# A change to a kernel

A Trainium2 kernel in raw Bass. Each change is traced through the code before it is run; then its result is given, and at the end why.

## The inputs

From the reference program:

~~~python
kernel_name = 'mk_gnn_preln_d1_gnn_r8_0395eb'
_drawn_inputs = setup_inputs
def setup_inputs(seed: int=0):
    np.random.seed(seed)
    _w = jnp.asarray
    def _rec_inputs():
        import jax
        import jax.numpy as jnp
        _gk = jax.random.key(seed)
        x = -0.000202 + 1 * jax.random.normal(jax.random.fold_in(_gk, 1), (12500, 64), jnp.float32)
        src = jax.random.randint(jax.random.fold_in(_gk, 2), (400000,), 0, 12500, jnp.int32)
        dst = jax.random.randint(jax.random.fold_in(_gk, 3), (400000,), 0, 12500, jnp.int32)
        _o = jnp.argsort(dst, stable=True)
        src = src[_o]
        dst = dst[_o]
        edge_attr_64 = -5.16925e-05 + 1.00005 * jax.random.normal(jax.random.fold_in(_gk, 12), (400000, 64), jnp.float32)
        return (x, src, dst, edge_attr_64)
    x, src, dst, edge_attr_64 = _rec_inputs()
    def _L0_gnn_setup():
        import jax, jax.numpy as jnp
        import numpy as np
        N_NODES = 12500
        N_EDGES = 200000
        N_GRAPHS = 256
        NODE = 64
        EDGE = 64
        GLOB = 64
        HID = 64
        def _lin_init(key, fan_in, fan_out):
            kw, kb = jax.random.split(key)
            bound = 1.0 / np.sqrt(fan_in)
            W = jax.random.uniform(kw, (fan_in, fan_out), minval=-bound, maxval=bound, dtype=jnp.float32)
            b = jax.random.uniform(kb, (fan_out,), minval=-bound, maxval=bound, dtype=jnp.float32)
            return (W, b)
        key = jax.random.key(seed)
        ks = jax.random.split(key, 9)
        x = jax.random.normal(ks[0], (N_NODES, NODE), dtype=jnp.float32)
        edge_index = jax.random.randint(ks[1], (2, N_EDGES), 0, N_NODES, dtype=jnp.int32)
        edge_attr = jax.random.normal(ks[2], (N_EDGES, EDGE), dtype=jnp.float32)
        u = jax.random.normal(ks[3], (N_GRAPHS, GLOB), dtype=jnp.float32)
        batch = jnp.sort(jax.random.randint(ks[4], (N_NODES,), 0, N_GRAPHS, dtype=jnp.int32))
        W1a, b1a = _lin_init(ks[5], NODE + EDGE, HID)
        W1b, b1b = _lin_init(ks[6], HID, HID)
        W2a, b2a = _lin_init(ks[7], NODE + HID + GLOB, HID)
        W2b, b2b = _lin_init(ks[8], HID, NODE)
        return {'x': x, 'edge_index': edge_index, 'edge_attr': edge_attr, 'u': u, 'batch': batch, 'W1a': W1a, 'b1a': b1a, 'W1b': W1b, 'b1b': b1b, 'W2a': W2a, 'b2a': b2a, 'W2b': W2b, 'b2b': b2b}
    _L0_gnn_all = _L0_gnn_setup()
    _L0_gnn_in = {k: v for k, v in _L0_gnn_all.items() if k in ('u', 'W1a', 'b1a', 'W1b', 'b1b', 'W2a', 'b2a', 'W2b', 'b2b')}
    del _L0_gnn_all
    return {'x': x, 'src': src, 'dst': dst, 'edge_attr_64': edge_attr_64, 'L0_gnn_u': _L0_gnn_in['u'], 'L0_gnn_W1a': _L0_gnn_in['W1a'], 'L0_gnn_b1a': _L0_gnn_in['b1a'], 'L0_gnn_W1b': _L0_gnn_in['W1b'], 'L0_gnn_b1b': _L0_gnn_in['b1b'], 'L0_gnn_W2a': _L0_gnn_in['W2a'], 'L0_gnn_b2a': _L0_gnn_in['b2a'], 'L0_gnn_W2b': _L0_gnn_in['W2b'], 'L0_gnn_b2b': _L0_gnn_in['b2b']}
def setup_inputs(seed=0):
    import zlib
    import numpy as np
    out = dict(_drawn_inputs(seed))
    spreads = {}
    factors = {'edge_attr_64': 5.505, 'L0_gnn_b1a': 8.0, 'L0_gnn_b1b': 4.402}
    for name, (base, spread) in spreads.items():
        noise = np.random.default_rng([zlib.crc32(name.encode()), seed]).standard_normal(out[name].shape)
        drawn = base * np.exp(spread * noise) if base else spread * noise
        out[name] = jnp.asarray(drawn.astype(out[name].dtype))
    for name, factor in factors.items():
        out[name] = (out[name] * factor).astype(out[name].dtype)
    return out
~~~

## The kernel

This version passes the check below. Parts that the changes do not touch are left out, as marked.

~~~python
from contextlib import ExitStack
import numpy as np
import concourse.bass as bass
from concourse import mybir
from concourse.alu_op_type import AluOpType as ALU
F32 = mybir.dt.float32
I32 = mybir.dt.int32
ACT = mybir.ActivationFunctionType
AX = mybir.AxisListType
ALPHA = 1.6732632423543772
LAM = 1.0507009873554805
EPS = 1e-5
D = 64
NODES = 12500
NP, NT = 125, 100
SPLIT = 112
EDGES = 400000
TILE = 128
TILES = EDGES // TILE
GT = 5
CG = 5
CHUNK_TILES = GT * CG
CHUNKS = TILES // CHUNK_TILES
GROUPS = TILES // GT
CE = CHUNK_TILES * TILE
RAW = 2
RING = 2 * CG
WIN = 32
WIDE = 512
WIDES = -(-NODES // WIDE)
ACC_COLS = WIDES * WIDE
BANK = 512
LN_TILES = (12, 20, 24, 24, 20)
assert sum(LN_TILES) == NT
RAW_TILES = (24, 16, 10)
assert sum(RAW_TILES) == RAW * CHUNK_TILES
LT = max(LN_TILES + RAW_TILES)
LCHUNKS = len(LN_TILES)
QT = 4
NODE_Y = 128
LEFT_TILES = ((2, 4), (4, 4))
LEFT = len(LEFT_TILES) * TILE
ROWS = 48
ROWS_AT = LEFT - TILE
DVE_COLS = range(0, 112)
ACT_COLS = [e for e in range(LEFT) if e not in DVE_COLS and e not in range(ROWS_AT, ROWS_AT + ROWS)]
DVE_TURNS = (24, 24, 24, 24, 16)
ACT_TURNS = (24, 16, 16, 16, 24)
assert sum(DVE_TURNS) == len(DVE_COLS) and sum(ACT_TURNS) == len(ACT_COLS)
U16 = mybir.dt.uint16
ROUND = 8388608.0
M = NODES // CHUNKS
GATHERS = [GT - sum(g == q for g, _ in LEFT_TILES) for q in range(CG)]
LAST_GATHERS = GATHERS[CG - 1]
assert M * CHUNKS == NODES and M <= 128
def build(nc, x, src_t, src_left, dst_t, dst_first, edge_t, u0, W1a, b1a, W1bT, b1b, W2a, b2a, W2b, b2b, out):
    P_dram = nc.dram_tensor("message_table", (NODES, D), F32, kind="Internal").ap()
    pair_dram = nc.dram_tensor("pair_of", (CHUNKS, LEFT), U16, kind="Internal").ap()
    half_dram = nc.dram_tensor("half_of", (2, CHUNKS, LEFT), F32, kind="Internal").ap()
    h_dram = nc.dram_tensor("normed", (NODES, D), F32, kind="Internal").ap()
    with ExitStack() as ctx:
        def sb(name, shape, dt=F32):
            return ctx.enter_context(nc.sbuf_tensor(name, shape, dt))
        def sem(name):
            return ctx.enter_context(nc.semaphore(name))
        x_sb = sb("x_sb", [128, NT * D])
        raw = sb("raw", [128, RAW * CHUNK_TILES, D])
        sq = sb("sq", [128, 2, LT, D])
        G = sb("G", [128, RING, GT * D])
        P_st = G[:, :, :].rearrange("p s d -> p (s d)")[0:NP, 0:2 * LT * D].rearrange("p (b t d) -> p b t d", b=2, d=D)
        pairs = sb("pairs", [128, NODES // 2])
        hT = sb("hT", [128, 2, QT // 2 * 128])
        stat = sb("stat", [128, 2, 4, LT])
        acc = sb("acc", [128, ACC_COLS])
        dstl = sb("dstl", [128, TILES])
        base_i = sb("base_i", [128, GROUPS], I32)
        due_i = sb("due_i", [128, CHUNKS], I32)
        ea = [sb(f"ea{b}", [128, CE]) for b in range(2)]
        idx = [sb(f"idx{b}", [128, CHUNK_TILES], I32) for b in range(2)]
        Z = sb("Z", [128, 2, GT * D])
        E = sb("E", [128, 2, GT * D])
        S = sb("S", [128, CG, GT, D + 1])
        hot = sb("hot", [128, CG, GT, WIN])
        iota_i = sb("iota_i", [128, WIN], I32)
        W_dup = sb("W_dup", [128, D])
        cols = sb("cols", [128, 2, LEFT])
        half = sb("half", [128, 2, LEFT])
        pair = [sb(f"pair{b}", [1, LEFT], U16) for b in range(2)]
        row = [sb(f"row{b}", [1, ROWS], U16) for b in range(2)]
        mid = sb("mid", [128, 1])
        ident = sb("ident", [128, 128])
        ln_alpha = sb("ln_alpha", [128, 1])
# ... lines 93 to 124 left out
        far = x_sb[:, 0:TILES]
        iota = x_sb[:, TILES + GROUPS:TILES + GROUPS + WIDE]
        wide_i = x_sb[:, TILES + GROUPS + WIDE:TILES + GROUPS + 2 * WIDE].bitcast(I32)
        left = hot[0:CHUNKS, 0:2, :, :].rearrange("p q t w -> p (q t w)")[:, 0:LEFT // 2].bitcast(U16)
        pair_of = hot[0:CHUNKS, 2:4, :, :].rearrange("p q t w -> p (q t w)")[:, 0:LEFT // 2].bitcast(U16)
        whole = Z[0:CHUNKS, 0, 0:LEFT]
        odd = Z[0:CHUNKS, 1, 0:LEFT]
        even = E[0:CHUNKS, 0, 0:LEFT]
        late_mask = x_sb[:, TILES:TILES + GROUPS]
        ps = ctx.enter_context(nc.psum_tensor("ps", [128, 8, BANK], F32))
        def z_ps(par):
            return ps[:, par, 0:GT * D]
        def relu_ps(par):
            return ps[:, 6 + par, 0:GT * D]
        def agg_ps(par):
            return ps[0:D + 1, 2 + par, 0:WIN]
        u_ps = ps[0:D + 1, 7, 0:D]
        wm_ps = ps[0:D + 1, 7, D:2 * D]
        wo_ps = ps[0:D + 1, 7, 2 * D:3 * D]
        out_ps = ps[0:1, 4, NODE_Y:NODE_Y + 1]
        iota_ps = ps[:, 5, 0:WIN]
        cols_ps = ps[:, 5, BANK - len(DVE_COLS):BANK]
        due_ps = ps[:, 5, WIN + 2 * LT:WIN + 2 * LT + CHUNKS]
        def mean_ps(k):
            return ps[0:ln_chunks[k][0], 5, WIN + (k % 2) * LT:WIN + (k % 2) * LT + ln_chunks[k][2]]
        def base_ps(g0, g1):
            return ps[:, 4 if g0 == 0 else 6, 0:g1 - g0]
# ... lines 152 to 167 left out
        acc_clear = sem("acc_clear")
        dve_self = sem("dve_self")
# ... lines 170 to 189 left out
        left_out = sem("left_out")
# ... lines 191 to 194 left out
        blank_ok = sem("blank_ok")
        cols_step = sem("cols_step")
        dve_filled = sem("dve_filled")
        dve_cols = sem("dve_cols")
        act_cols = sem("act_cols")
        mask_ok = sem("mask_ok")
        flag_ok = sem("flag_ok")
        ea_in = [sem(f"ea_in{b}") for b in range(2)]
# ... lines 203 to 212 left out
        acc_ok = sem("acc_ok")
# ... lines 214 to 248 left out
        h_v = h_dram.rearrange("(p t) d -> p (t d)", t=NT)
        N_W = 13 * 16
        PARTS = ((0, SPLIT), (SPLIT, NP))
        def runs(wanted):
            found = []
            for e in wanted:
                if found and found[-1][0] + found[-1][1] == e and found[-1][1] < 16:
                    found[-1][1] += 1
                else:
                    found.append([e, 1])
            return found
# ... lines 260 to 265 left out
        for k, (_, _, n, _) in enumerate(ln_chunks):
# ... lines 267 to 269 left out
        CLEARS = 6
        def pair_cols(k, t0, nt):
            first = (sum(LN_TILES[:k]) + t0) // 2
            return pairs[:, :].rearrange("q (p t) -> q t p", t=NT // 2)[:, first:first + nt // 2, :]
        def load_x(eng, chunks):
            for k in chunks:
                for a, b in PARTS:
                    eng.dma_start(x_sb[a:b, ln_cols[k]], x_v[a:b, ln_cols[k]]).then_inc(x_in[k], 16)
        block = ctx.enter_context(nc.Block())
        @block.sync
        def _(sp):
            def load_idx(c, par):
                sp.dma_start(idx[par][:, :], src_t[:, bass.ds(c * CHUNK_TILES, CHUNK_TILES)]).then_inc(idx_in[par], 16)
            def load_edges(c, par):
                sp.dma_start(ea[par][0:D, :], edge_t[bass.ds(c, 1), :, :].rearrange("c d e -> (c d) e")
                             ).then_inc(ea_in[par], 16)
            def load_nodes(m, par, signal):
                for j, t in enumerate((h_dram, x)):
                    sp.dma_start(hx[:, par, j, :], t[bass.ds(m * M, M), :]).then_inc(signal, 16)
            def load_lists(c, par):
                sp.dma_start(pair[par][:, :], pair_dram[bass.ds(c, 1), :]).then_inc(list_in[par], 16)
                for j in range(2):
                    sp.dma_start(half[j * D:(j + 1) * D, par, :], half_dram[j, bass.ds(c, 1), :].broadcast_to((D, LEFT))
                                 ).then_inc(list_in[par], 16)
            def load_row_list(c, par):
                sp.dma_start(row[par][:, :], src_left[bass.ds(c, 1), ROWS_AT:ROWS_AT + ROWS]).then_inc(row_list_in[par], 16)
            def fetch_rows(par):
                s = par * CG + LEFT_TILES[-1][0]
                t = LEFT_TILES[-1][1]
                for r0 in range(0, ROWS, 16):
                    _, listed = nc.values_load_multi_w_load_instructions(
                        row[par][0:1, r0:r0 + 16], [mybir.EngineType.SP], min_val=0, max_val=NODES - 1,
                        skip_runtime_bounds_check_because="src holds rows of x")
                    for r, value in enumerate(listed):
                        sp.dma_start(G[r0 + r:r0 + r + 1, s, t * D:(t + 1) * D], P_dram[bass.ds(value, 1), :]
                                     ).then_inc(row_in[par], 16)
            load_idx(0, 0)
            sp.dma_start(left, src_left).then_inc(left_in, 16)
            load_idx(1, 1)
            load_x(sp, range(2, LCHUNKS))
# ... lines 310 to 338 left out
            def step(c, par, n, lists, waits=True, next_idx=True, next_lists=True, next_rows=True):
                sp.wait_ge(z_ok, (c - 1) * CG)
                load_edges(c, par)
                if waits:
                    sp.wait_ge(nd.o, c - 2)
                load_nodes(c - 2, par, hx_in[par])
                if next_lists:
                    if waits:
                        sp.wait_ge(dve_cols, c - 2)
                        sp.wait_ge(act_cols, c - 2)
                        sp.sem_inc(rows_step, 1)
                    load_lists(c + 1, 1 - par)
                if next_idx:
                    if waits:
                        sp.wait_ge(g_in[(1 - par) * CG + CG - 1], n * (16 * LAST_GATHERS))
                        sp.sem_inc(rows_step, 1)
                    load_idx(c + 1, 1 - par)
                sp.wait_ge(row_list_in[par], lists * 16)
                sp.sem_inc(rows_step, 1)
                if waits:
                    sp.wait_ge(zg_ok, c * CG + (LEFT_TILES[-1][0] + 1 - RING))
                    sp.sem_inc(rows_step, 1)
                fetch_rows(par)
                if next_rows:
                    load_row_list(c + 2, par)
# ... lines 364 to 370 left out
            load_lists(2, 0)
            sp.wait_ge(blank_ok, 2 * len(LEFT_TILES) + 2)
            step(2, 0, 0, 1, waits=False, next_idx=False)
            sp.wait_ge(g_in[CG - 1], 16 * LAST_GATHERS)
            load_idx(4, 0)
            sp.wait_ge(dve_cols, 1)
            sp.wait_ge(act_cols, 1)
            step(3, 1, 0, 1, waits=False, next_idx=False)
            with sp.Fori(0, (CHUNKS - 7) // 2) as i:
                step(i * 2 + 4, 0, i + 1, i + 2)
# ... lines 381 to 405 left out
            def gather(dst_rows, table, par, tile, signal):
                pool.indirect_dma_start(dst_rows, None, table,
                                        bass.IndirectOffsetOnAxis(idx[par][:, tile:tile + 1], 0)).then_inc(signal, 16)
# ... lines 409 to 447 left out
        def _(act):
# ... lines 449 to 454 left out
            def square(k):
                rows, tiles, n, _ = ln_chunks[k]
                act.wait_ge(xc_ok, k + 1)
                if k >= 2:
                    act.wait_ge(var_ok, k - 1)
                nc.scalar.activation(sq[0:rows, k % 2, 0:n, :], tiles, ACT.Square).then_inc(sq_ok, 1)
            def deviation(k):
                rows, _, n, _ = ln_chunks[k]
                act.wait_ge(var_ok, k + 1)
                nc.scalar.activation(stat[0:rows, k % 2, 2, 0:n], stat[0:rows, k % 2, 1, 0:n], ACT.Sqrt, bias=eps[0:rows, :],
                                     scale=1.0 / D).then_inc(std_ok, 1)
# ... lines 466 to 475 left out
            def copy_p(n):
                k, t0, nt = units[n]
                rows, tiles, _, gathered = ln_chunks[k]
                to = tiles if gathered else P_st[:, k % 2, :, :]
                if not gathered and k >= 2 and t0 == 0:
                    act.wait_ge(p_out[k % 2], 32 * (k // 2))
                act.wait_ge(p_ps_ok, n + 1)
                nc.scalar.copy(to[:, t0:t0 + nt, :], ps[0:rows, 2 + n % 2, 0:nt * D].rearrange("p (t d) -> p t d", d=D)
                               ).then_inc(p_copied, 1)
            cleared = 0
            def clear_part():
                nonlocal cleared
                end = ACC_COLS if cleared == CLEARS - 1 else (cleared + 1) * (ACC_COLS // CLEARS)
                start = cleared * (ACC_COLS // CLEARS)
                nc.scalar.copy(acc[:, start:end], zero[:, :].broadcast_to((128, end - start))).then_inc(acc_clear, 1)
                cleared += 1
# ... lines 492 to 521 left out
            for par in range(2):
                for q, t in LEFT_TILES:
                    nc.scalar.copy(G[:, par * CG + q, t * D:(t + 1) * D], zero[:, :].broadcast_to((128, D))).then_inc(blank_ok, 1)
                nc.scalar.copy(cols[:, par, ROWS_AT:ROWS_AT + ROWS], zero[:, :].broadcast_to((128, ROWS))).then_inc(blank_ok, 1)
            turn = [None]
            def fill(par, q):
                at = sum(ACT_TURNS[:q])
                wanted = ACT_COLS[at:at + ACT_TURNS[q]]
                for e0, n in runs(wanted):
                    _, listed = nc.values_load_multi_w_load_instructions(
                        pair[par][0:1, e0:e0 + n], [mybir.EngineType.Activation], min_val=0, max_val=NODES // 2 - 1,
                        skip_runtime_bounds_check_because="half of a row of x")
                    for e, value in zip(range(e0, e0 + n), listed):
                        last = nc.scalar.mul(cols[:, par, e:e + 1], pairs[:, bass.ds(value, 1)], half[:, par, e:e + 1])
                if q == CG - 1:
                    last.then_inc(act_cols, 1)
            def exp_relu(c, par, q, first=False, fills=True):
                slot = (par + q) % 2
                act.wait_ge(zg_ok, c * CG + (q + 1))
                if not (first and q < 2):
                    act.wait_ge(s_ok, c * CG + (q - 1))
                if fills and q == 0:
                    act.wait_ge(list_in[1 - par], 48 if isinstance(c, int) else (turn[0] + (1 + par)) * 48)
                nc.scalar.activation(E[:, slot, :], Z[:, slot, :], ACT.Exp, bias=ln_alpha[:, :])
                nc.scalar.activation(relu_ps(slot), Z[:, slot, :], ACT.Relu).then_inc(er_ok, 1)
                if fills:
                    fill(1 - par, q)
            def node_hT(m, w):
                act.wait_ge(w.hT_ps, m + 1)
                nc.scalar.copy(nhT[0:D, :], ps[0:D, 4, 0:M]).then_inc(w.hT, 1)
            def node_exp(m, w):
                act.wait_ge(w.y1, m + 1)
                nc.scalar.activation(y_exp[:, :], y[:, :], ACT.Exp, bias=ln_alpha[0:M, :])
                nc.scalar.activation(y_relu_ps, y[:, :], ACT.Relu).then_inc(w.er, 1)
            def node_vT(m, w):
                act.wait_ge(w.vT_ps, m + 1)
                nc.scalar.copy(nvT[0:D, :], ps[0:D, 4, 0:M]).then_inc(w.vT, 1)
            def node_store(m, par, w, signal):
                act.wait_ge(w.o, m + 2)
                act.dma_start(out[bass.ds(m * M, M), :], o_st[:, par, :]).then_inc(signal, 16)
            def chunk(c, par, fills=True):
                m = c - 2
                exp_relu(c, par, 0, fills=fills)
                node_hT(m, nd)
                exp_relu(c, par, 1, fills=fills)
                exp_relu(c, par, 2, fills=fills)
                node_exp(m, nd)
                exp_relu(c, par, 3, fills=fills)
                node_vT(m, nd)
                exp_relu(c, par, 4, fills=fills)
                node_store(m, par, nd, o_out[par])
# ... lines 573 to 590 left out
            def node_tile(m, par, w, signal, early=False):
                if not early:
                    node_hT(m, w)
                node_exp(m, w)
                node_vT(m, w)
                node_store(m, par, w, signal)
# ... lines 597 to 605 left out
        def _(dve):
            HALF = (CHUNKS - 3) // 4
            steps = {dve_self: 0, slow_self: 0}
            def link(ins, s=dve_self):
                steps[s] += 1
                ins.then_inc(s, 1)
                dve.wait_ge(s, steps[s])
            def over_tiles(col, rows, n):
                return col.rearrange("p (t o) -> p t o", o=1).broadcast_to((rows, n, D))
# ... lines 615 to 630 left out
            def centre(k):
                rows, h, n, gathered = ln_chunks[k]
                if gathered:
                    dve.wait_ge(raw_in[k - LCHUNKS], 16 * n)
                else:
                    dve.wait_ge(x_in[k], 32)
                st = stat[0:rows, k % 2, :, 0:n]
                link(nc.vector.tensor_reduce(out=st[:, 0, :], in_=h, op=ALU.add, axis=AX.X))
                link(nc.vector.tensor_scalar(mean_ps(k), st[:, 0, :], -1.0 / D, None, ALU.mult))
                nc.vector.tensor_tensor(h, h, over_tiles(mean_ps(k), rows, n), ALU.add).then_inc(xc_ok, 1)
            def variance(k):
                rows, _, n, _ = ln_chunks[k]
                dve.wait_ge(sq_ok, k + 1)
                nc.vector.tensor_reduce(out=stat[0:rows, k % 2, 1, 0:n], in_=sq[0:rows, k % 2, 0:n, :], op=ALU.add,
                                        axis=AX.X).then_inc(var_ok, 1)
            def normalise(k):
                rows, h, n, _ = ln_chunks[k]
                st = stat[0:rows, k % 2, :, 0:n]
                dve.wait_ge(std_ok, k + 1)
                link(nc.vector.reciprocal(mean_ps(k), st[:, 2, :]))
                nc.vector.scalar_tensor_tensor(out=h, in0=h, scalar=0.0, in1=over_tiles(mean_ps(k), rows, n),
                                               op0=ALU.max, op1=ALU.mult).then_inc(h_ok, 1)
            def ones_row(b):
                nc.vector.memset(ea[b][D:D + 1, :], 1.0).then_inc(ones_ok, 1)
            def prepare_weights():
                link(nc.vector.tensor_reduce(out=rs[:, 0:1], in_=W1bT_s[:, :], op=ALU.add, axis=AX.X))
                nc.vector.scalar_tensor_tensor(out=L_mean[:, D:D + 1], in0=rs[:, 0:1], scalar=-ALPHA * LAM,
                                               in1=b1b_s[:, :], op0=ALU.mult, op1=ALU.add)
                nc.vector.tensor_scalar(L_mean[:, 0:D], W1bT_s[:, :], LAM, None, ALU.mult)
                nc.vector.tensor_scalar(W_out[0:D, :], W2b_s[:, :], LAM, None, ALU.mult).then_inc(wprep_ok, 1)
            def finish_weights():
                dve.wait_ge(small_ok, 3)
                nc.vector.tensor_copy(W_mean[:, 0:D], wm_ps)
                nc.vector.scalar_tensor_tensor(out=W_out[D:D + 1, :], in0=wo_ps[D:D + 1, :], scalar=-ALPHA * LAM,
                                               in1=W_out[D:D + 1, :], op0=ALU.mult, op1=ALU.add)
                nc.vector.tensor_tensor(W_h[D:D + 1, :], W_h[D:D + 1, :], u_ps[D:D + 1, :], ALU.add).then_inc(wprep_ok, 1)
            last = len(ln_chunks) - 1
            def pairs_and_halves():
                dve.wait_ge(left_in, 16)
                link(nc.vector.tensor_scalar(whole, left, 0.5, -0.25, ALU.mult, ALU.add))
                link(nc.vector.tensor_scalar(whole, whole, ROUND, None, ALU.add))
                link(nc.vector.tensor_scalar(whole, whole, -ROUND, None, ALU.add))
                nc.vector.tensor_copy(pair_of, whole)
                link(nc.vector.scalar_tensor_tensor(out=odd, in0=whole, scalar=-2.0, in1=left, op0=ALU.mult, op1=ALU.add))
                nc.vector.tensor_scalar(even, odd, -1.0, 1.0, ALU.mult, ALU.add).then_inc(left_ok, 1)
            centre(0)
            pairs_and_halves()
# ... lines 678 to 711 left out
            normalise(last)
            ones_row(1)
            dve.wait_ge(acc_clear, CLEARS)
            dve.wait_ge(left_out, 3 * 16)
            def fill(par, q):
                at = sum(DVE_TURNS[:q])
                for e0, n in runs(DVE_COLS[at:at + DVE_TURNS[q]]):
                    _, listed = nc.values_load_multi_w_load_instructions(
                        pair[par][0:1, e0:e0 + n], [mybir.EngineType.DVE], min_val=0, max_val=NODES // 2 - 1,
                        skip_runtime_bounds_check_because="half of a row of x")
                    for e, value in zip(range(e0, e0 + n), listed):
                        k = e - DVE_COLS[0]
                        last = nc.vector.tensor_reduce(out=cols_ps[:, k:k + 1], in_=pairs[:, bass.ds(value, 1)], op=ALU.add,
                                                       axis=AX.X)
                if q == CG - 1:
                    last.then_inc(dve_filled, 1)
            def choose_halves(c, par):
                dve.wait_ge(dve_filled, c - 1)
                at = slice(DVE_COLS[0], DVE_COLS[-1] + 1)
                nc.vector.tensor_tensor(cols[:, par, at], cols_ps, half[:, par, at], ALU.mult).then_inc(dve_cols, 1)
            def add_window(g, par):
                base = dve.value_load(base_i[0:1, bass.ds(g, 1)], min_val=0, max_val=NODES - 1)
                dve.wait_ge(agg_ok, g + 1)
                window = acc[0:D + 1, bass.ds(base, WIN)]
                nc.vector.tensor_tensor(window, window, agg_ps(par), ALU.add).then_inc(acc_ok, 1)
            def combine(c, par, q, first=False, fills=True):
                rows = raw[:, c * CHUNK_TILES + q * GT:c * CHUNK_TILES + (q + 1) * GT, :].rearrange("p t d -> p (t d)") \
                    if isinstance(c, int) and c < RAW else G[:, par * CG + q, :]
                slot = (par + q) % 2
                if not first:
                    dve.wait_ge(agg_ok, c * CG + (q + 1 - CG))
                nc.vector.tensor_tensor(
                    hot[:, q, :, :], iota_ps.rearrange("p (o w) -> p o w", o=1).broadcast_to((128, GT, WIN)),
                    dstl[:, bass.ds(c * CHUNK_TILES + q * GT, GT)].rearrange("p (t o) -> p t o", o=1).broadcast_to(
                        (128, GT, WIN)), ALU.is_equal).then_inc(hot_ok, 1)
                if not (isinstance(c, int) and c < RAW):
                    dve.wait_ge(g_in[par * CG + q], gathers(c, par) * (16 * GATHERS[q]))
                    if q == LEFT_TILES[-1][0]:
                        dve.wait_ge(row_in[par], gathers(c, par) * (16 * ROWS))
                dve.wait_ge(z_ok, c * CG + (q + 1))
                if fills and q == 0:
                    dve.wait_ge(list_in[1 - par], 48 if isinstance(c, int) else (turn[0] + (1 + par)) * 48)
                    if not (isinstance(c, int) and c < RAW):
                        dve.wait_ge(dve_cols, c - 1)
                nc.vector.tensor_tensor(Z[:, slot, :], rows, z_ps(slot), ALU.add).then_inc(zg_ok, 1)
                if fills:
                    fill(1 - par, q)
                dve.wait_ge(er_ok, c * CG + (q + 1))
                nc.vector.scalar_tensor_tensor(
                    out=S[:, q, :, 0:D], in0=E[:, slot, :].rearrange("p (t d) -> p t d", d=D), scalar=ALPHA,
                    in1=relu_ps(slot).rearrange("p (t d) -> p t d", d=D), op0=ALU.min, op1=ALU.add).then_inc(s_ok, 1)
                if not (first and q == 0):
                    if not (first and q == 1):
                        dve.wait_ge(acc_ok, c * CG + (q - 1))
                    add_window(c * CG + (q - 1), (par + q + 1) % 2)
                if fills and q == CG - 1:
                    choose_halves(c + 1, 1 - par)
            turn = [None]
            def gathers(c, par):
                return (CHUNKS - 1) // 2 if isinstance(c, int) else turn[0] + 1
            def node_totals(m, w):
                nc.vector.tensor_reduce(out=tot[:, :], in_=acc[0:D + 1, bass.ds(m * M, M)].rearrange("p (m o) -> p m o", o=1),
                                        op=ALU.add, axis=AX.X).then_inc(w.tot, 1)
# ... lines 775 to 783 left out
            def node_s(m, w):
                dve.wait_ge(w.er, m + 1)
                nc.vector.scalar_tensor_tensor(out=y[:, :], in0=y_exp[:, :], scalar=ALPHA, in1=y_relu_ps,
                                               op0=ALU.min, op1=ALU.add).then_inc(w.v, 1)
            def node_out(m, par, w, out_sem, stores):
                dve.wait_ge(out_sem, (stores + 1) * 16)
                dve.wait_ge(w.o_ps, m + 1)
                nc.vector.tensor_tensor(o_st[:, par, :], o_ps, hx[:, par, 1, :], ALU.add).then_inc(w.o, 1)
            def chunk(c, par, stores, fills=True):
                m = c - 2
                combine(c, par, 0, fills=fills)
                dve.wait_ge(acc_ok, c * CG)
                node_totals(m, nd)
                combine(c, par, 1, fills=fills)
                node_first(m, nd, loop_self)
                combine(c, par, 2, fills=fills)
                node_s(m, nd)
                combine(c, par, 3, fills=fills)
                combine(c, par, 4, fills=fills)
                dve.wait_ge(hx_in[par], (stores + 1) * 32)
                node_out(m, par, nd, o_out[par], stores)
# ... lines 805 to 807 left out
            def loop(a, b):
                with dve.Fori(a, b) as i:
                    turn[0] = i
                    chunk(i * 2 + 2, 0, i)
                    chunk(i * 2 + 3, 1, i)
# ... lines 813 to 819 left out
            nc.vector.tensor_copy(flag[:, 0:1], flag_f[:, :])
            nc.vector.tensor_tensor(flag[:, 1:2], flag_f[:, :], late[0:1, :], ALU.add).then_inc(flag_ok, 1)
            chunk(CHUNKS - 1, 0, (CHUNKS - 3) // 2, fills=False)
            dve.wait_ge(acc_ok, GROUPS - 1)
            add_window(GROUPS - 1, (GROUPS - 1) % 2)
            dve.wait_ge(acc_ok, GROUPS)
            with dve.If(dve.value_load(flag[0:1, 0:1], min_val=0, max_val=2 * EDGES) != 0):
                base_b = base_i[:, :].rearrange("p (g o) -> p g o", o=1).broadcast_to((128, GROUPS, GT))
# ... lines 828 to 876 left out
        def _(pe):
# ... lines 878 to 908 left out
            pe.wait_ge(wprep_ok, 2)
            pe.wait_ge(p_copied, len(units))
            def sum_group(c, par, q, first=False):
                pq = (q - 1) % CG
                pe.wait_ge(s_ok, c * CG + q)
                pe.wait_ge(hot_ok, c * CG + q)
                if not (first and q < 3):
                    pe.wait_ge(acc_ok, c * CG + (q - 2))
                for t in range(GT):
                    last = mm(agg_ps((par + q + 1) % 2), S[:, pq, t, :], hot[:, pq, t, :], start=(t == 0), stop=(t == GT - 1))
                last.then_inc(agg_ok, 1)
            def edge_group(c, par, loads, q, first=False):
                slot = (par + q) % 2
                if q == 0:
                    pe.wait_ge(ea_in[par], loads * 16)
                    if isinstance(c, int) and c < 2:
                        pe.wait_ge(ones_ok, c + 1)
                if not (first and q < 2):
                    pe.wait_ge(zg_ok, c * CG + (q - 1))
                offloaded = not (isinstance(c, int) and c < RAW)
                for t in range(GT):
                    e0 = (q * GT + t) * TILE
                    last = mm(z_ps(slot)[:, t * D:(t + 1) * D], ea[par][0:D + 1, e0:e0 + TILE], W_edge[:, :],
                              start=True, stop=not (offloaded and (q, t) in LEFT_TILES))
                    if offloaded and (q, t) in LEFT_TILES:
                        if (q, t) == LEFT_TILES[0]:
                            pe.wait_ge(dve_cols, c - 1)
                            pe.wait_ge(act_cols, c - 1)
                            pe.sem_inc(cols_step, 1)
                        k0 = LEFT_TILES.index((q, t)) * TILE
                        last = mm(z_ps(slot)[:, t * D:(t + 1) * D], cols[:, par, k0:k0 + TILE], W_dup[:, :],
                                  start=False, stop=True)
                last.then_inc(z_ok, 1)
                if not (first and q == 0):
                    sum_group(c, par, q, first)
            def node_hT(m, par, w, hx_sem, loads):
                pe.wait_ge(w.o, m + 1)
                pe.wait_ge(hx_sem, loads * 32)
                pe.sem_inc(node_step, 1)
                nc.tensor.transpose(ps[0:D, 4, 0:M], hx[:, par, 0, :], ident[0:M, 0:M]).then_inc(w.hT_ps, 1)
            def node_first(m, w):
                pe.wait_ge(w.hT, m + 1)
                pe.wait_ge(w.tot, m + 1)
                mm(y_ps, nhT[:, :], W_h[:, :], start=True, stop=True)
                mm(ps[0:M, 4, NODE_Y + D:NODE_Y + 2 * D + 1], tot[:, :], W_mean[:, :], start=True, stop=True).then_inc(w.yz, 1)
            def node_vT(m, w):
                pe.wait_ge(w.v, m + 1)
                pe.sem_inc(node_step, 1)
                nc.tensor.transpose(ps[0:D, 4, 0:M], y[:, :], ident[0:M, 0:M]).then_inc(w.vT_ps, 1)
            def node_out(m, w):
                pe.wait_ge(w.vT, m + 1)
                mm(o_ps, nvT[:, :], W_out[:, :], start=True, stop=True).then_inc(w.o_ps, 1)
            def chunk(c, par, loads):
                m = c - 2
                edge_group(c, par, loads, 0)
                node_hT(m, par, nd, hx_in[par], loads - 1)
                edge_group(c, par, loads, 1)
                node_first(m, nd)
                edge_group(c, par, loads, 2)
                edge_group(c, par, loads, 3)
                node_vT(m, nd)
                edge_group(c, par, loads, 4)
                node_out(m, nd)
# ... lines 972 to 994 left out
            def node_tile(m, par, w, hx_sem, loads, early=False):
                if not early:
                    node_hT(m, par, w, hx_sem, loads)
                node_first(m, w)
                node_vT(m, w)
                node_out(m, w)
# ... lines 1001 to 1005 left out
def kernel(x, src, dst, edge_attr_64, L0_gnn_u, L0_gnn_W1a, L0_gnn_b1a, L0_gnn_W1b, L0_gnn_b1b, L0_gnn_W2a, L0_gnn_b2a,
# ... lines 1007 to 1010 left out
    arrays = {
        "x": a(x),
        "src_t": np.ascontiguousarray(a(src).reshape(TILES, TILE).T),
        "src_left": np.ascontiguousarray(np.stack(
            [a(src).view(np.uint16).reshape(CHUNKS, CG, GT, TILE, 2)[:, q, t, :, 0] for q, t in LEFT_TILES], axis=1
        ).reshape(CHUNKS, LEFT)),
        "dst_t": np.ascontiguousarray(a(dst).reshape(TILES, TILE).T),
        "dst_first": np.ascontiguousarray(a(dst).reshape(GROUPS, GT * TILE)[:, 0].reshape(1, GROUPS)),
# ... lines 1019 to 1030 left out
    args = [nc.dram_tensor(name, v.shape, mybir.dt.from_np(v.dtype), kind="ExternalInput").ap() for name, v in arrays.items()]
    out = nc.dram_tensor("out", (NODES, D), F32, kind="ExternalOutput").ap()
# ... lines 1033 to 1036 left out
~~~

## The check

Each version is built for the chip and then run in the instruction-level simulator with its race detector on. The run must end, and the outputs must be finite and agree with the reference within bounds. A version can fail by a data race, a semaphore race, a deadlock, NaN or inf, wrong values, a read of memory that it has not written, or a refusal by the build. The simulator fills memory that was never written with NaN and refuses most reads of bytes that still belong to an earlier tile.

## Change 1, to the kernel above

~~~diff
--- before.py
+++ after.py
@@ -41,21 +41,22 @@
 LEFT_TILES = ((2, 4), (4, 4))
 LEFT = len(LEFT_TILES) * TILE
 ROWS = 48
-ROWS_AT = LEFT - TILE
-DVE_COLS = range(0, 112)
-ACT_COLS = [e for e in range(LEFT) if e not in DVE_COLS and e not in range(ROWS_AT, ROWS_AT + ROWS)]
-DVE_TURNS = (24, 24, 24, 24, 16)
-ACT_TURNS = (24, 16, 16, 16, 24)
+ROWS_AT = LEFT - ROWS
+DVE_COLS = range(0, 88)
+ACT_COLS = range(88, ROWS_AT)
+DVE_TURNS = (20, 16, 16, 16, 20)
+ACT_TURNS = (24, 24, 24, 24, 24)
 assert sum(DVE_TURNS) == len(DVE_COLS) and sum(ACT_TURNS) == len(ACT_COLS)
-U16 = mybir.dt.uint16
 ROUND = 8388608.0
+PAIRS_AT = 16512
+ACC_AT = 41536
 M = NODES // CHUNKS
 GATHERS = [GT - sum(g == q for g, _ in LEFT_TILES) for q in range(CG)]
 LAST_GATHERS = GATHERS[CG - 1]
 assert M * CHUNKS == NODES and M <= 128
 def build(nc, x, src_t, src_left, dst_t, dst_first, edge_t, u0, W1a, b1a, W1bT, b1b, W2a, b2a, W2b, b2b, out):
     P_dram = nc.dram_tensor("message_table", (NODES, D), F32, kind="Internal").ap()
-    pair_dram = nc.dram_tensor("pair_of", (CHUNKS, LEFT), U16, kind="Internal").ap()
+    pair_dram = nc.dram_tensor("pair_of", (CHUNKS, LEFT), I32, kind="Internal").ap()
     half_dram = nc.dram_tensor("half_of", (2, CHUNKS, LEFT), F32, kind="Internal").ap()
     h_dram = nc.dram_tensor("normed", (NODES, D), F32, kind="Internal").ap()
     with ExitStack() as ctx:
@@ -63,15 +64,15 @@
             return ctx.enter_context(nc.sbuf_tensor(name, shape, dt))
         def sem(name):
             return ctx.enter_context(nc.semaphore(name))
+        pairs = sb("pairs", [128, NODES // 2])
+        acc = sb("acc", [128, ACC_COLS])
         x_sb = sb("x_sb", [128, NT * D])
         raw = sb("raw", [128, RAW * CHUNK_TILES, D])
         sq = sb("sq", [128, 2, LT, D])
         G = sb("G", [128, RING, GT * D])
         P_st = G[:, :, :].rearrange("p s d -> p (s d)")[0:NP, 0:2 * LT * D].rearrange("p (b t d) -> p b t d", b=2, d=D)
-        pairs = sb("pairs", [128, NODES // 2])
         hT = sb("hT", [128, 2, QT // 2 * 128])
         stat = sb("stat", [128, 2, 4, LT])
-        acc = sb("acc", [128, ACC_COLS])
         dstl = sb("dstl", [128, TILES])
         base_i = sb("base_i", [128, GROUPS], I32)
         due_i = sb("due_i", [128, CHUNKS], I32)
@@ -84,9 +85,8 @@
         iota_i = sb("iota_i", [128, WIN], I32)
         W_dup = sb("W_dup", [128, D])
         cols = sb("cols", [128, 2, LEFT])
-        half = sb("half", [128, 2, LEFT])
-        pair = [sb(f"pair{b}", [1, LEFT], U16) for b in range(2)]
-        row = [sb(f"row{b}", [1, ROWS], U16) for b in range(2)]
+        pair = [sb(f"pair{b}", [1, LEFT], I32) for b in range(2)]
+        row = [sb(f"row{b}", [1, ROWS], I32) for b in range(2)]
         mid = sb("mid", [128, 1])
         ident = sb("ident", [128, 128])
         ln_alpha = sb("ln_alpha", [128, 1])
@@ -125,8 +125,10 @@
         far = x_sb[:, 0:TILES]
         iota = x_sb[:, TILES + GROUPS:TILES + GROUPS + WIDE]
         wide_i = x_sb[:, TILES + GROUPS + WIDE:TILES + GROUPS + 2 * WIDE].bitcast(I32)
-        left = hot[0:CHUNKS, 0:2, :, :].rearrange("p q t w -> p (q t w)")[:, 0:LEFT // 2].bitcast(U16)
-        pair_of = hot[0:CHUNKS, 2:4, :, :].rearrange("p q t w -> p (q t w)")[:, 0:LEFT // 2].bitcast(U16)
+        half = x_sb[:, TILES + GROUPS + 2 * WIDE:TILES + GROUPS + 2 * WIDE + 2 * LEFT].rearrange("p (b e) -> p b e", b=2)
+        window_at = x_sb[0:1, NT * D - 8 * CHUNKS - 8:NT * D - 8].bitcast(I32)
+        left = hot[0:CHUNKS, :, :, :].rearrange("p q t w -> p (q t w)")[:, 0:LEFT].bitcast(I32)
+        pair_of = hot[0:CHUNKS, :, :, :].rearrange("p q t w -> p (q t w)")[:, LEFT:2 * LEFT].bitcast(I32)
         whole = Z[0:CHUNKS, 0, 0:LEFT]
         odd = Z[0:CHUNKS, 1, 0:LEFT]
         even = E[0:CHUNKS, 0, 0:LEFT]
@@ -136,14 +138,14 @@
             return ps[:, par, 0:GT * D]
         def relu_ps(par):
             return ps[:, 6 + par, 0:GT * D]
-        def agg_ps(par):
-            return ps[0:D + 1, 2 + par, 0:WIN]
+        agg_ps = ps[0:D + 1, 2, 0:WIN]
         u_ps = ps[0:D + 1, 7, 0:D]
         wm_ps = ps[0:D + 1, 7, D:2 * D]
         wo_ps = ps[0:D + 1, 7, 2 * D:3 * D]
         out_ps = ps[0:1, 4, NODE_Y:NODE_Y + 1]
         iota_ps = ps[:, 5, 0:WIN]
-        cols_ps = ps[:, 5, BANK - len(DVE_COLS):BANK]
+        dve_ps = ps[:, 5, BANK - len(DVE_COLS):BANK]
+        act_ps = ps[:, 3, 0:len(ACT_COLS)]
         due_ps = ps[:, 5, WIN + 2 * LT:WIN + 2 * LT + CHUNKS]
         def mean_ps(k):
             return ps[0:ln_chunks[k][0], 5, WIN + (k % 2) * LT:WIN + (k % 2) * LT + ln_chunks[k][2]]
@@ -195,8 +197,8 @@
         blank_ok = sem("blank_ok")
         cols_step = sem("cols_step")
         dve_filled = sem("dve_filled")
-        dve_cols = sem("dve_cols")
-        act_cols = sem("act_cols")
+        act_filled = sem("act_filled")
+        cols_ok = sem("cols_ok")
         mask_ok = sem("mask_ok")
         flag_ok = sem("flag_ok")
         ea_in = [sem(f"ea_in{b}") for b in range(2)]
@@ -249,10 +251,13 @@
         h_v = h_dram.rearrange("(p t) d -> p (t d)", t=NT)
         N_W = 13 * 16
         PARTS = ((0, SPLIT), (SPLIT, NP))
+        def held_at(address, start, n, size=1):
+            index = (address - start).with_bounds(min_val=0, max_val=4 * (n - size), guaranteed_mod_val=0, out_of_modulus=4)
+            return bass.ds(index // 4, size)
         def runs(wanted):
             found = []
             for e in wanted:
-                if found and found[-1][0] + found[-1][1] == e and found[-1][1] < 16:
+                if found and found[-1][0] + found[-1][1] == e and found[-1][1] < 24:
                     found[-1][1] += 1
                 else:
                     found.append([e, 1])
@@ -289,7 +294,8 @@
             def load_lists(c, par):
                 sp.dma_start(pair[par][:, :], pair_dram[bass.ds(c, 1), :]).then_inc(list_in[par], 16)
                 for j in range(2):
-                    sp.dma_start(half[j * D:(j + 1) * D, par, :], half_dram[j, bass.ds(c, 1), :].broadcast_to((D, LEFT))
+                    sp.dma_start(half[j * D:(j + 1) * D, par, 0:ROWS_AT],
+                                 half_dram[j, bass.ds(c, 1), 0:ROWS_AT].broadcast_to((D, ROWS_AT))
                                  ).then_inc(list_in[par], 16)
             def load_row_list(c, par):
                 sp.dma_start(row[par][:, :], src_left[bass.ds(c, 1), ROWS_AT:ROWS_AT + ROWS]).then_inc(row_list_in[par], 16)
@@ -301,7 +307,8 @@
                         row[par][0:1, r0:r0 + 16], [mybir.EngineType.SP], min_val=0, max_val=NODES - 1,
                         skip_runtime_bounds_check_because="src holds rows of x")
                     for r, value in enumerate(listed):
-                        sp.dma_start(G[r0 + r:r0 + r + 1, s, t * D:(t + 1) * D], P_dram[bass.ds(value, 1), :]
+                        e = TILE - ROWS + r0 + r
+                        sp.dma_start(G[e:e + 1, s, t * D:(t + 1) * D], P_dram[bass.ds(value, 1), :]
                                      ).then_inc(row_in[par], 16)
             load_idx(0, 0)
             sp.dma_start(left, src_left).then_inc(left_in, 16)
@@ -344,8 +351,7 @@
                 load_nodes(c - 2, par, hx_in[par])
                 if next_lists:
                     if waits:
-                        sp.wait_ge(dve_cols, c - 2)
-                        sp.wait_ge(act_cols, c - 2)
+                        sp.wait_ge(cols_ok, c - 2)
                         sp.sem_inc(rows_step, 1)
                     load_lists(c + 1, 1 - par)
                 if next_idx:
@@ -373,8 +379,7 @@
             step(2, 0, 0, 1, waits=False, next_idx=False)
             sp.wait_ge(g_in[CG - 1], 16 * LAST_GATHERS)
             load_idx(4, 0)
-            sp.wait_ge(dve_cols, 1)
-            sp.wait_ge(act_cols, 1)
+            sp.wait_ge(cols_ok, 1)
             step(3, 1, 0, 1, waits=False, next_idx=False)
             with sp.Fori(0, (CHUNKS - 7) // 2) as i:
                 step(i * 2 + 4, 0, i + 1, i + 2)
@@ -526,15 +531,15 @@
             turn = [None]
             def fill(par, q):
                 at = sum(ACT_TURNS[:q])
-                wanted = ACT_COLS[at:at + ACT_TURNS[q]]
-                for e0, n in runs(wanted):
+                for e0, n in runs(ACT_COLS[at:at + ACT_TURNS[q]]):
                     _, listed = nc.values_load_multi_w_load_instructions(
-                        pair[par][0:1, e0:e0 + n], [mybir.EngineType.Activation], min_val=0, max_val=NODES // 2 - 1,
-                        skip_runtime_bounds_check_because="half of a row of x")
+                        pair[par][0:1, e0:e0 + n], [mybir.EngineType.Activation], min_val=PAIRS_AT,
+                        max_val=PAIRS_AT + 2 * NODES - 4, skip_runtime_bounds_check_because="made from src, which holds rows of x")
                     for e, value in zip(range(e0, e0 + n), listed):
-                        last = nc.scalar.mul(cols[:, par, e:e + 1], pairs[:, bass.ds(value, 1)], half[:, par, e:e + 1])
+                        k = e - ACT_COLS[0]
+                        last = nc.scalar.copy(act_ps[:, k:k + 1], pairs[:, held_at(value, PAIRS_AT, NODES // 2)])
                 if q == CG - 1:
-                    last.then_inc(act_cols, 1)
+                    last.then_inc(act_filled, 1)
             def exp_relu(c, par, q, first=False, fills=True):
                 slot = (par + q) % 2
                 act.wait_ge(zg_ok, c * CG + (q + 1))
@@ -542,6 +547,8 @@
                     act.wait_ge(s_ok, c * CG + (q - 1))
                 if fills and q == 0:
                     act.wait_ge(list_in[1 - par], 48 if isinstance(c, int) else (turn[0] + (1 + par)) * 48)
+                    if not (isinstance(c, int) and c < RAW):
+                        act.wait_ge(cols_ok, c - 1)
                 nc.scalar.activation(E[:, slot, :], Z[:, slot, :], ACT.Exp, bias=ln_alpha[:, :])
                 nc.scalar.activation(relu_ps(slot), Z[:, slot, :], ACT.Relu).then_inc(er_ok, 1)
                 if fills:
@@ -670,7 +677,7 @@
                 link(nc.vector.tensor_scalar(whole, left, 0.5, -0.25, ALU.mult, ALU.add))
                 link(nc.vector.tensor_scalar(whole, whole, ROUND, None, ALU.add))
                 link(nc.vector.tensor_scalar(whole, whole, -ROUND, None, ALU.add))
-                nc.vector.tensor_copy(pair_of, whole)
+                nc.vector.tensor_scalar(pair_of, whole, 4.0, float(PAIRS_AT), ALU.mult, ALU.add)
                 link(nc.vector.scalar_tensor_tensor(out=odd, in0=whole, scalar=-2.0, in1=left, op0=ALU.mult, op1=ALU.add))
                 nc.vector.tensor_scalar(even, odd, -1.0, 1.0, ALU.mult, ALU.add).then_inc(left_ok, 1)
             centre(0)
@@ -712,32 +719,48 @@
             normalise(last)
             ones_row(1)
             dve.wait_ge(acc_clear, CLEARS)
+            by_chunk = base_i[0:1, :].rearrange("p (c q) -> p c q", q=CG)
+            window_by_chunk = window_at.rearrange("p (c q) -> p c q", q=8)
+            nc.vector.memset(window_at, 0)
             dve.wait_ge(left_out, 3 * 16)
+            link(nc.vector.tensor_scalar(window_by_chunk[:, :, 1:CG], by_chunk[:, :, 0:CG - 1], 4.0, float(ACC_AT),
+                                         ALU.mult, ALU.add))
+            link(nc.vector.tensor_scalar(window_by_chunk[:, 1:CHUNKS, 0:1], by_chunk[:, 0:CHUNKS - 1, CG - 1:CG], 4.0,
+                                         float(ACC_AT), ALU.mult, ALU.add))
+            windows = [None]
+            def load_windows(c):
+                _, windows[0] = nc.values_load_multi_w_load_instructions(
+                    window_at[:, bass.ds(c * 8, 8)], [mybir.EngineType.DVE], min_val=ACC_AT, max_val=ACC_AT + 4 * (NODES - 1),
+                    skip_runtime_bounds_check_because="made from dst, which holds rows of x")
             def fill(par, q):
                 at = sum(DVE_TURNS[:q])
                 for e0, n in runs(DVE_COLS[at:at + DVE_TURNS[q]]):
                     _, listed = nc.values_load_multi_w_load_instructions(
-                        pair[par][0:1, e0:e0 + n], [mybir.EngineType.DVE], min_val=0, max_val=NODES // 2 - 1,
-                        skip_runtime_bounds_check_because="half of a row of x")
+                        pair[par][0:1, e0:e0 + n], [mybir.EngineType.DVE], min_val=PAIRS_AT,
+                        max_val=PAIRS_AT + 2 * NODES - 4, skip_runtime_bounds_check_because="made from src, which holds rows of x")
                     for e, value in zip(range(e0, e0 + n), listed):
                         k = e - DVE_COLS[0]
-                        last = nc.vector.tensor_reduce(out=cols_ps[:, k:k + 1], in_=pairs[:, bass.ds(value, 1)], op=ALU.add,
-                                                       axis=AX.X)
+                        last = nc.vector.tensor_reduce(out=dve_ps[:, k:k + 1], in_=pairs[:, held_at(value, PAIRS_AT, NODES // 2)],
+                                                       op=ALU.add, axis=AX.X)
                 if q == CG - 1:
                     last.then_inc(dve_filled, 1)
             def choose_halves(c, par):
                 dve.wait_ge(dve_filled, c - 1)
                 at = slice(DVE_COLS[0], DVE_COLS[-1] + 1)
-                nc.vector.tensor_tensor(cols[:, par, at], cols_ps, half[:, par, at], ALU.mult).then_inc(dve_cols, 1)
-            def add_window(g, par):
-                base = dve.value_load(base_i[0:1, bass.ds(g, 1)], min_val=0, max_val=NODES - 1)
+                nc.vector.tensor_tensor(cols[:, par, at], dve_ps, half[:, par, at], ALU.mult)
+                dve.wait_ge(act_filled, c - 1)
+                at = slice(ACT_COLS[0], ACT_COLS[-1] + 1)
+                nc.vector.tensor_tensor(cols[:, par, at], act_ps, half[:, par, at], ALU.mult).then_inc(cols_ok, 1)
+            def add_window(g, at):
                 dve.wait_ge(agg_ok, g + 1)
-                window = acc[0:D + 1, bass.ds(base, WIN)]
-                nc.vector.tensor_tensor(window, window, agg_ps(par), ALU.add).then_inc(acc_ok, 1)
+                window = acc[0:D + 1, held_at(at, ACC_AT, ACC_COLS, WIN)]
+                nc.vector.tensor_tensor(window, window, agg_ps, ALU.add).then_inc(acc_ok, 1)
             def combine(c, par, q, first=False, fills=True):
                 rows = raw[:, c * CHUNK_TILES + q * GT:c * CHUNK_TILES + (q + 1) * GT, :].rearrange("p t d -> p (t d)") \
                     if isinstance(c, int) and c < RAW else G[:, par * CG + q, :]
                 slot = (par + q) % 2
+                if q == 0:
+                    load_windows(c)
                 if not first:
                     dve.wait_ge(agg_ok, c * CG + (q + 1 - CG))
                 nc.vector.tensor_tensor(
@@ -751,9 +774,12 @@
                 dve.wait_ge(z_ok, c * CG + (q + 1))
                 if fills and q == 0:
                     dve.wait_ge(list_in[1 - par], 48 if isinstance(c, int) else (turn[0] + (1 + par)) * 48)
-                    if not (isinstance(c, int) and c < RAW):
-                        dve.wait_ge(dve_cols, c - 1)
                 nc.vector.tensor_tensor(Z[:, slot, :], rows, z_ps(slot), ALU.add).then_inc(zg_ok, 1)
+                if q == 0 and not (isinstance(c, int) and c < RAW):
+                    choose_halves(c, par)
+                    if fills:
+                        dve.wait_ge(cols_ok, c - 1)
+                        dve.sem_inc(cols_step, 1)
                 if fills:
                     fill(1 - par, q)
                 dve.wait_ge(er_ok, c * CG + (q + 1))
@@ -763,9 +789,7 @@
                 if not (first and q == 0):
                     if not (first and q == 1):
                         dve.wait_ge(acc_ok, c * CG + (q - 1))
-                    add_window(c * CG + (q - 1), (par + q + 1) % 2)
-                if fills and q == CG - 1:
-                    choose_halves(c + 1, 1 - par)
+                    add_window(c * CG + (q - 1), windows[0][q])
             turn = [None]
             def gathers(c, par):
                 return (CHUNKS - 1) // 2 if isinstance(c, int) else turn[0] + 1
@@ -821,7 +845,7 @@
             nc.vector.tensor_tensor(flag[:, 1:2], flag_f[:, :], late[0:1, :], ALU.add).then_inc(flag_ok, 1)
             chunk(CHUNKS - 1, 0, (CHUNKS - 3) // 2, fills=False)
             dve.wait_ge(acc_ok, GROUPS - 1)
-            add_window(GROUPS - 1, (GROUPS - 1) % 2)
+            add_window(GROUPS - 1, dve.value_load(base_i[0:1, GROUPS - 1:GROUPS], min_val=0, max_val=NODES - 1) * 4 + ACC_AT)
             dve.wait_ge(acc_ok, GROUPS)
             with dve.If(dve.value_load(flag[0:1, 0:1], min_val=0, max_val=2 * EDGES) != 0):
                 base_b = base_i[:, :].rearrange("p (g o) -> p g o", o=1).broadcast_to((128, GROUPS, GT))
@@ -912,10 +936,10 @@
                 pq = (q - 1) % CG
                 pe.wait_ge(s_ok, c * CG + q)
                 pe.wait_ge(hot_ok, c * CG + q)
-                if not (first and q < 3):
-                    pe.wait_ge(acc_ok, c * CG + (q - 2))
+                if not (first and q < 2):
+                    pe.wait_ge(acc_ok, c * CG + (q - 1))
                 for t in range(GT):
-                    last = mm(agg_ps((par + q + 1) % 2), S[:, pq, t, :], hot[:, pq, t, :], start=(t == 0), stop=(t == GT - 1))
+                    last = mm(agg_ps, S[:, pq, t, :], hot[:, pq, t, :], start=(t == 0), stop=(t == GT - 1))
                 last.then_inc(agg_ok, 1)
             def edge_group(c, par, loads, q, first=False):
                 slot = (par + q) % 2
@@ -932,8 +956,7 @@
                               start=True, stop=not (offloaded and (q, t) in LEFT_TILES))
                     if offloaded and (q, t) in LEFT_TILES:
                         if (q, t) == LEFT_TILES[0]:
-                            pe.wait_ge(dve_cols, c - 1)
-                            pe.wait_ge(act_cols, c - 1)
+                            pe.wait_ge(cols_ok, c - 1)
                             pe.sem_inc(cols_step, 1)
                         k0 = LEFT_TILES.index((q, t)) * TILE
                         last = mm(z_ps(slot)[:, t * D:(t + 1) * D], cols[:, par, k0:k0 + TILE], W_dup[:, :],
@@ -1012,7 +1035,7 @@
         "x": a(x),
         "src_t": np.ascontiguousarray(a(src).reshape(TILES, TILE).T),
         "src_left": np.ascontiguousarray(np.stack(
-            [a(src).view(np.uint16).reshape(CHUNKS, CG, GT, TILE, 2)[:, q, t, :, 0] for q, t in LEFT_TILES], axis=1
+            [a(src).reshape(CHUNKS, CG, GT, TILE)[:, q, t, :] for q, t in LEFT_TILES], axis=1
         ).reshape(CHUNKS, LEFT)),
         "dst_t": np.ascontiguousarray(a(dst).reshape(TILES, TILE).T),
         "dst_first": np.ascontiguousarray(a(dst).reshape(GROUPS, GT * TILE)[:, 0].reshape(1, GROUPS)),
~~~

### Trace

1. The diff in order, without judgement.
 - Constants: `ROWS_AT` 128→208, `DVE_COLS` 0..87, `ACT_COLS` 88..207, new turns, `PAIRS_AT`, `ACC_AT`; `pair_dram` becomes I32.
 - SBUF: `pairs` and `acc` move first; `half` leaves its own tensor for `x_sb`; `pair`, `row`, `left`, `pair_of` become I32; `window_at` is new, in `x_sb` row 0.
 - PSUM: `agg_ps` becomes bank 2 only; `act_ps` is bank 3; `dve_ps` is the bank 5 tail.
 - Semaphores: `act_filled` and `cols_ok` replace `dve_cols` and `act_cols`.
 - Helpers: `held_at`; `runs` up to 24.
 - SP: `half` loads cover 0..207; rows go to partitions 80..127; `cols_ok` waits.
 - ACT: fill copies into `act_ps`; new `cols_ok` wait.
 - DVE: scaled `pair_of`, the window table, later `choose_halves`, `add_window` by address.
 - PE: `acc_ok` wait tightened, `cols_ok` wait. Host: `src_left` keeps whole int32 values.

2. Counts. 20+16+16+16+20 = 88 and 5×24 = 120; 88+120 = 208 = `ROWS_AT`, and 48 more make 256. Tile (4,4) covers columns 128..255, so columns 208..255 are its edges 80..127, and `e = TILE - ROWS + r0 + r` runs 80..127. The G tile is zeroed whole and rows 80..127 fetched; `cols` 208..255 are zeroed by ACT. No edge is counted twice or lost.

3. Address arithmetic. `pairs` takes 6250×4 = 25000 bytes; 16512+25000 = 41512, and the next multiple of 32 is 41536 = `ACC_AT`. Would a wrong base matter? `held_at` subtracts the same `start` that was added, so the index is value/4 regardless. `pair_of` is 4·whole + 16512, at most 16512+24996, exact in fp32; the bound 4×(6250-1) = 24996 agrees. For `acc`, the bound is 4×(12800-32) = 51072 against 4×12499 = 49996. In bounds.
 `left*0.5-0.25` plus 2^23 still rounds 2k and 2k+1 to k. `left` and `pair_of` are 0:256 and 256:512 of 800 `hot` columns, so they are disjoint. The VectorE page of the Trainium skill says integer inputs are converted to fp32 and exact below 2^24, which covers the I32 operands.

4. Window table. Entry (c,q), q = 1..4, gets group 5c+q-1; entry (c,0) gets group 5c-1 from `by_chunk[:, 0:CHUNKS - 1, CG - 1:CG]`. At c=0, entries 1..4 are groups 0..3, and `add_window(c * CG + (q - 1), windows[0][q])` agrees. At c=60, q=0: group 299, the fifth of chunk 59. At c=124 the load covers 992..999 of 1000. Group 624 is added from `base_i` directly. Entries 5..7 and (0,0) are zero by the memset and never used: `first and q == 0` skips the latter. Both table writes are under `link`, so the register load follows completed data. The memset precedes the table write on the same in-order VectorE; does anything read between? No; the second write comes last in queue order, and the skill page's warning there is about read-after-write.

5. One bank for `agg_ps`. Sum of group g = 5c+q-1 now waits `acc_ok >= c * CG + (q - 1)` = g, so additions 0..g-1 are done. Group 0 (q=1, first) has no wait; group 1 (q=2) waits 1; at c=1, q=0 group 4 waits 4. DVE adds group g only after `agg_ok >= g + 1`. PE write and DVE read of bank 2 therefore alternate.
 Is there a cycle? Addition g-1 sits in combine of edge group g, which needs z of group g; PE issued that before edge group g+1, whose tail holds sum g. PE's dependency runs backwards only.

6. Bank 3 and the fills. During c=1, ACT fills for chunk 2 and increments `act_filled` to 1. DVE at combine(2,q=0) waits `dve_filled` 1 and `act_filled` 1, writes `cols`, and the second multiply raises `cols_ok` to 1. ACT at c=2 waits `cols_ok` ≥ 1 before refilling `act_ps`; DVE waits the same before refilling `dve_ps`. So ACT writes and DVE reads of bank 3 never meet. Middle c=60: `cols_ok` ≥ 59, raised by choose of chunk 60. Last c=124: 123 fills have run (c=1..123), choose waits 123, PE waits 123. Earlier use of bank 3 by `copy_p` is drained by PE's `p_copied` wait, which reaches ACT through `z_ok` and `zg_ok`.

7. Could moving `choose_halves` deadlock? At chunk c ACT waits `cols_ok` c-1 before `er_ok`; DVE runs choose before its `er_ok` wait, needing only ACT fills of c-1. PE waits at q=2, after z of q=0 was issued. SP step 3 waits `cols_ok` 1, met in combine(2,0), which needs chunk 2's edges, loaded in step 2. In steady state SP step c waits for choose of c-1, whose edges came with step c-1. No cycle.

8. Reuse of `half` and `pair`. `load_lists(c+1, 1-par)` overwrites chunk c-1's data after `cols_ok` c-2, which is choose of c-1, the last reader; that choose also implies both fills. `cols[par]` is rewritten at c after z of (c,0), hence after PE's reads for c-2. PE's blank columns are ordered through `act_filled` and `cols_ok`.
 `cols_step` now has two incrementing engines; no printed line waits on it, so there is no ambiguous wait.

9. Aliases in `x_sb`. 3125+625+512+512 = 4774; `half` is 4774..5285, `window_at` 5392..6391, below 6400. They are disjoint from `far`, `late_mask`, `iota`, `wide_i`. Earlier holders are normalised tiles 74 to 99. The question is whether the store of those tiles to `h_dram` and PE's reads finish before `nc.vector.memset(window_at, 0)` and before `load_lists(2, 0)`. The printed DVE wait right before the memset is `acc_clear`; the store, `products` and SP's waits are in omitted lines. No unordered pair can be shown from the printed lines, and none is assumed. This stays the open risk.

10. Operand legality. ACT copies fp32 into PSUM, DVE reads one PSUM input (`act_ps` or `dve_ps`) beside SBUF `half`, PE writes PSUM only. DMA touches SBUF and DRAM with equal dtypes: `row` and `pair` are I32 like `src_left` and `pair_dram`. Register use grows: 24 listed on ACT, 20 plus 8 windows on DVE; no printed limit is exceeded. `half` frees 2 KiB, while `pair` and `row` grow by about 1.2 KiB.

11. Weighing. Counts, semaphores, bank use and addresses all close. The riskiest new access is the memset of `window_at` and the DMA into `half` over old `x_sb` tiles, where the printed line right before the memset is `dve.wait_ge(acc_clear, CLEARS)` and SP's waits are omitted. For bank 3, `act.wait_ge(cols_ok, c - 1)` closes the reuse. The forecast is a pass, with a data race on `x_sb` as the alternative.

Verdict before the run: it passes the check (chance of passing: 66 in 100).

### Result

The version failed with a data race.

~~~text
RaceCondition: Single-core race (core 0)
WRITE(x_sb) without proper synchronization with prior op WRITE(x_sb) which is DVE instruction #86, but this WRITE is only synchronized with DVE instructions through #83.
Prior Instruction I-5189 : DVE Memset wait:S[acc_clear]>=6 out=[dt.int32@x_sb_set+5392:[[6400, 1], [1, 1000]]] mode=Const constant=0 
Current Instruction I-5191 : DVE TensorScalarPtr wait:S[left_out]>=48 out=[dt.int32@x_sb_set+5393:[[6400, 1], [8, 125], [1, 4]]] in=[dt.int32@base_i_set:[[625, 1], [5, 125], [1, 4]], 4, 41536] op0=AluOpType.mult reverse0=False op1=AluOpType.add reverse1=False apply_transpose=False is_tensor_scalar_addr=False is_scalar_tensor_tensor=False is_tensor_tensor_scan=False negate_second_output=False  update:S[dve_self]++1
~~~

## Trying a fix

The current instruction, I-5191, is the first table write: from x_sb+5393, step 8, count 125, 4 elements each. The prior one, I-5189, is `nc.vector.memset(window_at, 0)`, 1000 elements from 5392, so columns 1..4 of every row of 8 are written twice. The memset is DVE #86; I-5191 has synchronized with DVE only through #83. Its `left_out` wait concerns the stores, and the memset raises no semaphore. Queue order does not order completion: zeros could land over addresses. Step 4 looked only for a read between the writes. The added, unlinked memset set it off.

A repair can make the table writes wait for the memset. `link` raises `dve_self` and waits; placed on the memset, it covers both table writes and the never-overwritten zeros. The two table writes are disjoint, and both are already linked.

~~~diff
--- before.py
+++ after.py
@@ -722,5 +722,5 @@
             by_chunk = base_i[0:1, :].rearrange("p (c q) -> p c q", q=CG)
             window_by_chunk = window_at.rearrange("p (c q) -> p c q", q=8)
-            nc.vector.memset(window_at, 0)
+            link(nc.vector.memset(window_at, 0))
             dve.wait_ge(left_out, 3 * 16)
             link(nc.vector.tensor_scalar(window_by_chunk[:, :, 1:CG], by_chunk[:, :, 0:CG - 1], 4.0, float(ACC_AT),
~~~

The memset now raises `dve_self`, and VectorE waits for that count before either table write, closing the write-after-write pair. `link` counts its own steps, so later waits shift with it, and the memset waits on nothing later, so no deadlock arises. The remaining risk is a fault that the early stop hid, chiefly the DMA into `half` over old `x_sb` tiles, whose ordering rests on left-out lines. The printed semaphore chains close, so a pass is likely. Chance of passing: 85 in 100.

The patched version passed the check.

The pass confirms that the missing completion wait on the memset was the fault, and the patch cures it without undoing any part of the change. It gives up VectorE's freedom to go on before the zeros have landed. That `left_out` "concerns the stores" is likely but rests on left-out lines. Clearing only the entries that the table writes leave out would also remove the overlap, but it was not run; the patched version was not run on a chip. The try's "Queue order does not order completion: zeros could land over addresses" says more than the message, which names only the missing synchronization.

## Why change 1 failed

Program order on VectorE does not order two overlapping writes for the race detector: the later one must be synchronized with the earlier one, as by a wait on the earlier one's increment, since the message counts synchronization "through #83". The rule comes from the message. Before the change there was no table to protect, since `add_window` loaded its base straight from `base_i`.

On a chip, the VectorE page of the Trainium skill measures stale same-engine reads after writes, and says a held-free next op can start before the earlier one finishes; it measures no write after write. Whether late zeros could land over the first addresses is not settled (not run).

The trace in hindsight. Step 4 went wrong. It asked of the memset and the table write "does anything read between? No", then closed with "the second write comes last in queue order". That tested only for a read and took VectorE issue order as completion order. It also set aside the cited read-after-write warning as inapplicable. The printed lines showed the fault: both table writes are wrapped in `link`, and the memset before them is not.

Step 9 did name this memset as the open risk, and step 11 forecast a race on `x_sb` as the alternative, but against older tile data, not the following write; the patched version keeps those accesses and passed, so the simulator found no race there. Step 11 called the memset one of the two riskiest accesses yet looked only backwards from it. Its claim that the semaphores "all close" was false.

Step 10's "about 1.2 KiB" is right: 2×512 for `pair` and 2×96 for `row`, 1216 bytes.

To carry over. When a change adds two overlapping writes on VectorE, such as a fill and a partial overwrite, check that the later one is synchronized with the earlier one, as by a wait on the earlier one's increment; queue order alone does not satisfy the race detector, even with no read between.
